# A change to a kernel

A Trainium2 kernel in Tile for eight cores. Each change is traced through the code before it is run; then its result is given, and at the end why.

## The reference

~~~python
import numpy as np
import jax
import jax.numpy as jnp
def _softmax(x, axis=-1):
    return jax.nn.softmax(x, axis=axis)
def _gelu(x):
    return jax.nn.gelu(x, approximate=True)
def _silu(x):
    return jax.nn.silu(x)
def _sigmoid(x):
    return jax.nn.sigmoid(x)
def _layernorm(x, axis=-1, eps=1e-05):
    m = jnp.mean(x, axis=axis, keepdims=True)
    v = jnp.var(x, axis=axis, keepdims=True)
    return (x - m) / jnp.sqrt(v + eps)
def _scatter_add(tgt, idx, src, axis=0):
    return tgt.at[idx].add(src)
def _segment_sum(src, seg, n):
    return jax.ops.segment_sum(src, seg, n)
kernel_name = 'mk_prb_d1_jaxref_r8_bd8a87'
def setup_float32(seed: int=0):
    np.random.seed(seed)
    _w = jnp.asarray
    def _L0_attn_setup():
        import jax, jax.numpy as jnp
        import numpy as np
        N_EMBD = 128
        BLOCK_SIZE = 256
        B = 8
        LN_EPS = 1e-05
        def _mlp(x, W1, b1, W2, b2):
            h = jax.nn.gelu(x @ W1 + b1, approximate=False)
            return h @ W2 + b2
        key = jax.random.key(0)
        ks = jax.random.split(key, 14)
        C = N_EMBD
        std = 0.02
        d = {'x': jax.random.normal(ks[0], (B, BLOCK_SIZE, C), dtype=jnp.float32)}
        names = ['q', 'k', 'v']
        i = 1
        for n in names:
            d[f'W1{n}'] = jax.random.normal(ks[i], (C, C), dtype=jnp.float32) * std
            i += 1
            d[f'b1{n}'] = jnp.zeros((C,), dtype=jnp.float32)
            d[f'W2{n}'] = jax.random.normal(ks[i], (C, C), dtype=jnp.float32) * std
            i += 1
            d[f'b2{n}'] = jnp.zeros((C,), dtype=jnp.float32)
        d['ln_w'] = jnp.ones((C,), dtype=jnp.float32)
        d['ln_b'] = jnp.zeros((C,), dtype=jnp.float32)
        return d
    _L0_attn_in = _L0_attn_setup()
    def _L0_ffn_setup():
        import jax, jax.numpy as jnp
        import numpy as np
        D = 128
        E = 12
        HS = 2 * D
        HR = 3 * D
        TAU = 1.5
        def _geglu(h):
            a, g = jnp.split(h, 2, axis=-1)
            return a * jax.nn.gelu(g, approximate=False)
        key = jax.random.key(0)
        ks = jax.random.split(key, 12)
        def xavier(k, shape):
            fan_in, fan_out = (shape[-2], shape[-1])
            lim = jnp.sqrt(6.0 / (fan_in + fan_out))
            return jax.random.uniform(k, shape, jnp.float32, -lim, lim)
        x = jax.random.normal(ks[0], (2, 128, D), jnp.float32)
        Ws1 = xavier(ks[1], (D, 2 * HS))
        bs1 = jnp.zeros((2 * HS,), jnp.float32)
        Ws2 = xavier(ks[2], (HS, D))
        bs2 = jnp.zeros((D,), jnp.float32)
        We1 = xavier(ks[3], (E, D, 2 * HR))
        be1 = jnp.zeros((E, 2 * HR), jnp.float32)
        We2 = xavier(ks[4], (E, HR, D))
        be2 = jnp.zeros((E, D), jnp.float32)
        Wr = xavier(ks[5], (D, E))
        br = jnp.zeros((E,), jnp.float32)
        return {'x': x, 'Ws1': Ws1, 'bs1': bs1, 'Ws2': Ws2, 'bs2': bs2, 'We1': We1, 'be1': be1, 'We2': We2, 'be2': be2, 'Wr': Wr, 'br': br}
    _L0_ffn_in = _L0_ffn_setup()
    _d = {'L0_attn_x': _L0_attn_in['x'], 'L0_attn_W1q': _L0_attn_in['W1q'], 'L0_attn_b1q': _L0_attn_in['b1q'], 'L0_attn_W2q': _L0_attn_in['W2q'], 'L0_attn_b2q': _L0_attn_in['b2q'], 'L0_attn_W1k': _L0_attn_in['W1k'], 'L0_attn_b1k': _L0_attn_in['b1k'], 'L0_attn_W2k': _L0_attn_in['W2k'], 'L0_attn_b2k': _L0_attn_in['b2k'], 'L0_attn_W1v': _L0_attn_in['W1v'], 'L0_attn_b1v': _L0_attn_in['b1v'], 'L0_attn_W2v': _L0_attn_in['W2v'], 'L0_attn_b2v': _L0_attn_in['b2v'], 'L0_attn_ln_w': _L0_attn_in['ln_w'], 'L0_attn_ln_b': _L0_attn_in['ln_b'], 'L0_ffn_Ws1': _L0_ffn_in['Ws1'], 'L0_ffn_bs1': _L0_ffn_in['bs1'], 'L0_ffn_Ws2': _L0_ffn_in['Ws2'], 'L0_ffn_bs2': _L0_ffn_in['bs2'], 'L0_ffn_We1': _L0_ffn_in['We1'], 'L0_ffn_be1': _L0_ffn_in['be1'], 'L0_ffn_We2': _L0_ffn_in['We2'], 'L0_ffn_be2': _L0_ffn_in['be2'], 'L0_ffn_Wr': _L0_ffn_in['Wr'], 'L0_ffn_br': _L0_ffn_in['br']}
    _x0 = _d['L0_attn_x']
    _d['L0_attn_x'] = jax.random.normal(jax.random.fold_in(jax.random.key(0), 1), (8, 512, 128), dtype=_x0.dtype)
    del _x0
    return _d
def reference_float32(L0_attn_x, L0_attn_W1q, L0_attn_b1q, L0_attn_W2q, L0_attn_b2q, L0_attn_W1k, L0_attn_b1k, L0_attn_W2k, L0_attn_b2k, L0_attn_W1v, L0_attn_b1v, L0_attn_W2v, L0_attn_b2v, L0_attn_ln_w, L0_attn_ln_b, L0_ffn_Ws1, L0_ffn_bs1, L0_ffn_Ws2, L0_ffn_bs2, L0_ffn_We1, L0_ffn_be1, L0_ffn_We2, L0_ffn_be2, L0_ffn_Wr, L0_ffn_br):
    def _L0_attn_ref(x, W1q, b1q, W2q, b2q, W1k, b1k, W2k, b2k, W1v, b1v, W2v, b2v, ln_w, ln_b):
        import jax, jax.numpy as jnp
        import numpy as np
        N_EMBD = 128
        BLOCK_SIZE = 256
        B = 8
        LN_EPS = 1e-05
        def _mlp(x, W1, b1, W2, b2):
            h = jax.nn.gelu(x @ W1 + b1, approximate=False)
            return h @ W2 + b2
        Bsz, T, C = x.shape
        q = _mlp(x, W1q, b1q, W2q, b2q)
        k = _mlp(x, W1k, b1k, W2k, b2k)
        v = _mlp(x, W1v, b1v, W2v, b2v)
        scale = np.sqrt(N_EMBD * BLOCK_SIZE).astype(np.float32)
        scores = jnp.einsum('bid,bjd->bij', q, k) / scale
        mask = jnp.tril(jnp.ones((T, T), dtype=scores.dtype))
        scores = scores * mask
        out = jnp.einsum('bij,bjd->bid', scores, v)
        mu = jnp.mean(out, axis=-1, keepdims=True)
        var = jnp.mean(jnp.square(out - mu), axis=-1, keepdims=True)
        out = (out - mu) * jax.lax.rsqrt(var + LN_EPS) * ln_w + ln_b
        return out
    def _L0_ffn_ref(x, Ws1, bs1, Ws2, bs2, We1, be1, We2, be2, Wr, br):
        import jax, jax.numpy as jnp
        import numpy as np
        D = 128
        E = 12
        HS = 2 * D
        HR = 3 * D
        TAU = 1.5
        def _geglu(h):
            a, g = jnp.split(h, 2, axis=-1)
            return a * jax.nn.gelu(g, approximate=False)
        B, T, Dm = x.shape
        xf = x.reshape(-1, Dm)
        ys = _geglu(xf @ Ws1 + bs1) @ Ws2 + bs2
        logits = (xf @ Wr + br) / TAU
        top_val, top_idx = jax.lax.top_k(logits, 2)
        top_w = jax.nn.softmax(top_val, axis=-1)
        onehot = jax.nn.one_hot(top_idx, E, dtype=x.dtype)
        w = jnp.einsum('nke,nk->ne', onehot, top_w)
        h = jnp.einsum('nd,edh->enh', xf, We1) + be1[:, None, :]
        act = _geglu(h)
        yE = jnp.einsum('enh,ehd->end', act, We2) + be2[:, None, :]
        yr = jnp.einsum('end,ne->nd', yE, w)
        return (ys + yr).reshape(B, T, Dm)
    x = L0_attn_x
    xn = _layernorm(x, axis=-1)
    x = x + _L0_attn_ref(xn, L0_attn_W1q, L0_attn_b1q, L0_attn_W2q, L0_attn_b2q, L0_attn_W1k, L0_attn_b1k, L0_attn_W2k, L0_attn_b2k, L0_attn_W1v, L0_attn_b1v, L0_attn_W2v, L0_attn_b2v, L0_attn_ln_w, L0_attn_ln_b) + _L0_ffn_ref(xn, L0_ffn_Ws1, L0_ffn_bs1, L0_ffn_Ws2, L0_ffn_bs2, L0_ffn_We1, L0_ffn_be1, L0_ffn_We2, L0_ffn_be2, L0_ffn_Wr, L0_ffn_br)
    return x
_drawn_inputs = setup_float32
def setup_float32(seed=0):
    import zlib
    import numpy as np
    out = dict(_drawn_inputs(seed))
    spreads = {'L0_attn_b1q': (0.0, 0.1),
     'L0_attn_b2q': (0.0, 0.1),
     'L0_attn_b1k': (0.0, 0.1),
     'L0_attn_b2k': (0.0, 0.1),
     'L0_attn_b1v': (0.0, 0.1),
     'L0_attn_b2v': (0.0, 0.1),
     'L0_attn_ln_w': (1.0, 0.2),
     'L0_attn_ln_b': (0.0, 0.1),
     'L0_ffn_bs1': (0.0, 0.1),
     'L0_ffn_bs2': (0.0, 0.1),
     'L0_ffn_be1': (0.0, 0.272),
     'L0_ffn_be2': (0.0, 0.1),
     'L0_ffn_br': (0.0, 0.1)}
    factors = {'L0_attn_W1v': 2.769}
    for name, (base, spread) in spreads.items():
        noise = np.random.default_rng([zlib.crc32(name.encode()), seed]).standard_normal(out[name].shape)
        drawn = base * np.exp(spread * noise) if base else spread * noise
        out[name] = jnp.asarray(drawn.astype(out[name].dtype))
    for name, factor in factors.items():
        out[name] = (out[name] * factor).astype(out[name].dtype)
    return out
def setup_inputs():
    return {k: jnp.asarray(v).astype(jnp.bfloat16) for k, v in setup_float32(0).items()}
def reference(**inputs):
    out = reference_float32(**{k: v.astype(jnp.float32) for k, v in inputs.items()})
    return jax.tree.map(lambda v: v.astype(jnp.bfloat16), out)
~~~

## The kernel

This version passes the check below. Parts that the changes do not touch are left out, as marked.

~~~python
import numpy as np
import concourse.bass as bass
import concourse.replica_groups as rg
from concourse import mybir
from concourse.ap import dram_disjoint_views
from concourse.libnrt import PhysicalAddress
BF = mybir.dt.bfloat16
F32 = mybir.dt.float32
AF = mybir.ActivationFunctionType
OP = mybir.AluOpType
ET = mybir.EngineType
E = 12
C = 128
TAU = 1.5
SCALE = float(1.0 / np.sqrt(np.float32(128 * 256)))
WIN = ((0, 64), (0, 96), (32, 128), (64, 128))
REACH = ((0, 1), (0, 1, 2), (1, 2, 3), (2, 3))
X = 32
def input_shard_spec():
    return {"L0_attn_x": (("core_a", "core_b", "hbm"), None, None)}
def _rank_phys(arm, r):
    return rg.logical_to_physical_core_id(arm.logical - arm.logical % 8 + r, arm.node_id_4)
def kernel(tc, ins, outs):
    nc = tc.nc
    out = outs[0]
    A = {k[len("L0_attn_"):]: v for k, v in ins.items() if k.startswith("L0_attn_")}
    Fn = {k[len("L0_ffn_"):]: v for k, v in ins.items() if k.startswith("L0_ffn_")}
    v, s, g, t_, sy = nc.vector, nc.scalar, nc.gpsimd, nc.tensor, nc.sync
# ... lines 29 to 33 left out
    ):
        def pt(name, tag=None, shape=(128, 512), dt=F32):
            return pp.tile(list(shape), dt, name=name, tag="bank", bufs=6)
        ordered = tc.manual_schedule(engines={ET.PE, ET.Activation, ET.DVE, ET.Pool, ET.SP})
        ordered.__enter__()
        x = cp.tile([128, 4, 128], BF, name="x")
        sy.dma_start(out=x[:].rearrange("p (u j) d -> p u j d", j=2), in_=A["x"][0].rearrange("(u p j) d -> p u j d", p=128, j=2))
        be1 = cp.tile([128, 768], BF, name="be1")
        rows = cp.tile([128, 128], BF, name="rows")
        brows = cp.tile([128, 128], BF, name="brows")
        onesb = cp.tile([128, 128], BF, name="onesb")
        mhalf = cp.tile([128, 4], F32, name="mhalf")
        nones = cp.tile([128, 128], BF, name="nones")
        P = wp.tile([128, 4, 6, 128, 2], BF, name="P")
# ... lines 48 to 57 left out
        Px = wp.tile([128, 2, 128], BF, name="Px")
        ax = wp.tile([128, 3, 128], BF, name="ax")
        offs = cp.tile([128, 5, E], BF, name="offs")
        thr = cp.tile([128, 9], F32, name="thr")
        BD = cp.tile([128, 4, 128], BF, name="BD")
        wcat = cp.tile([128, 4, 32], BF, name="wcat")
        v.memset(wcat[:], 0.0)
        v.memset(wcat[:, 0, E:E + 2], 1.0)
        zero = onesb[:].unsqueeze(1)
        s.activation(out=be1[:].rearrange("p (a b) -> p a b", b=128), in_=zero.to_broadcast([128, 6, 128]), func=AF.Copy, scale=0.0)
        s.activation(out=BD[:], in_=zero.to_broadcast([128, 4, 128]), func=AF.Copy, scale=0.0)
        s.activation(out=ax[:], in_=zero.to_broadcast([128, 3, 128]), func=AF.Copy, scale=0.0)
        R = {n: k for k, n in enumerate(("b1v", "b1q", "b1k", "b2q", "b2k", "bs1"))}
        B = {"b2v": 0}
        def load_row(eng, n, src):
            k = src[:].shape[0] // 128
            tile, r = (rows, R[n]) if n in R else (brows, B[n])
            eng.dma_start(out=tile[r:r + k, :], in_=src[:].rearrange("(r p) -> r p", p=128))
        Wr = cp.tile([128, E], BF, name="Wr")
        br = cp.tile([128, E], BF, name="br")
        W = {n: cp.tile([128, 128], BF, name=n) for n in ("W1q", "W1k", "W1v", "W2q", "W2k", "W2v")}
        sy.dma_start(out=Wr[:], in_=Fn["Wr"][:, :])
        sy.dma_start(out=br[:], in_=Fn["br"][:].partition_broadcast(128))
# ... lines 81 to 88 left out
        sy.dma_start(out=be1[0:E, :], in_=Fn["be1"][:, :])
        Ws1 = cp.tile([128, 2, 2, 128], BF, name="Ws1")
        sy.dma_start(out=Ws1[:], in_=Fn["Ws1"][:, :].rearrange("d (k j p) -> d k j p", k=2, j=2))
        W1 = cp.tile([128, E, 2, 128, 3], BF, name="W1")
        W2 = cp.tile([128, E, 3, 128], BF, name="W2")
        Ws2 = cp.tile([128, 2, 128], BF, name="Ws2")
        lnw = cp.tile([128, 128], BF, name="lnw")
        def load_w1(a, b):
            sy.dma_start(out=W1[:, a:b], in_=Fn["We1"][a:b].rearrange("e d (k p j) -> d e k p j", k=2, j=3))
        def load_w2(a, b):
            sy.dma_start(out=W2[:, a:b], in_=Fn["We2"][a:b].rearrange("e (p j) d -> p e j d", j=3))
        load_w1(0, 2)
        load_w2(0, 2)
        sy.dma_start(out=Ws2[:], in_=Fn["Ws2"][:, :].rearrange("(j p) d -> p j d", j=2))
        sy.dma_start(out=lnw[:], in_=A["ln_w"][:].partition_broadcast(128))
# ... lines 104 to 110 left out
        for t in range(4):
            sy.dma_start(out=BD[32 * t:32 * t + E, t, :], in_=Fn["be2"][:, :])
        for k, src in enumerate((Fn["bs2"], A["ln_b"])):
            sy.dma_start(out=BD[E + k:E + k + 1, :, :], in_=src[:].rearrange("(o k d) -> o k d", o=1, k=1).to_broadcast([1, 4, 128]))
        W1x = cp.tile([128, 2, 128, 3], BF, name="W1x")
        W2x = cp.tile([128, 3, 128], BF, name="W2x")
        idx = wp.tile([128, 8], mybir.dt.uint32, name="idx")
        warm = cp.tile([128, 4], F32, name="warm")
        s.activation(out=warm[:], in_=mhalf[:], func=AF.Gelu)
        ident = cp.tile([128, 128], BF, name="ident")
        g.affine_select(out=ident[:], in_=onesb[:], pattern=[[-1, 128]], compare_op=OP.is_equal, fill=0.0, base=0, channel_multiplier=1)
        mle = cp.tile([128, 128], BF, name="mle")
        g.affine_select(out=mle[:], in_=onesb[:], pattern=[[1, 128]], compare_op=OP.is_ge, fill=0.0, base=0, channel_multiplier=-1)
        iotaT = cp.tile([128, 512], BF, name="iotaT")
# ... lines 125 to 127 left out
        own = cp.tile([128, 128], BF, name="own")
        v.scalar_tensor_tensor(out=own[:], in0=ident[:], scalar=129.0, in1=mle[:], op0=OP.mult, op1=OP.subtract)
        cen = cp.tile([128, 128], BF, name="cen")
        v.scalar_tensor_tensor(out=cen[:], in0=onesb[:], scalar=-1.0 / 128, in1=ident[:], op0=OP.mult, op1=OP.add)
        dummy = pt("dummy")
        def spin(n):
            for _ in range(n):
                t_.matmul(dummy[:], lhsT=onesb[:], rhs=nones[:].unsqueeze(1).to_broadcast([128, 4, 128]), start=True, stop=True)
# ... lines 136 to 138 left out
        whl = wp.tile([128, 2, E], BF, name="whl")
        s.copy(out=whl[:, 0, :], in_=smp[:, 0:E])
# ... lines 141 to 143 left out
        xT = wp.tile([128, 512], BF, name="xT")
        s.copy(out=xT[:], in_=xTp[:].rearrange("p t c -> p (t c)"))
        acc = [pp.tile([128, 2, 128], F32, name="acc%d" % u, tag="acc", bufs=2) for u in range(2)]
# ... lines 147 to 149 left out
        st1 = wp.tile([128, 4, 6], F32, name="st1")
        mv1 = wp.tile([128, 4, 2], F32, name="mv1")
        ve1 = wp.tile([128, 4], F32, name="ve1")
        rstd1 = wp.tile([128, 4], F32, name="rstd1")
        bve = wp.tile([128, 4, E], F32, name="bve")
        def stats_of(u):
            for t in (2 * u, 2 * u + 1):
                v.bn_stats(out=st1[:, t, :], in_=x[:, t, :])
            for t in (2 * u, 2 * u + 1):
                v.bn_aggr(out=mv1[:, t, :], in_=st1[:, t, :])
            hs = slice(2 * u, 2 * u + 2)
            v.tensor_scalar(out=ve1[:, hs], in0=mv1[:, hs, 1], scalar1=1e-5, scalar2=None, op0=OP.add)
            g.tensor_tensor(out=rstd1[:, hs], in0=ve1[:, hs], in1=mhalf[:, hs], op=OP.pow)
        def bve_of(u):
            hs = slice(2 * u, 2 * u + 2)
            v.tensor_tensor(out=bve[:, hs], in0=ve1[:, hs].unsqueeze(2).to_broadcast([128, 2, E]), in1=br[:].unsqueeze(1).to_broadcast([128, 2, E]), op=OP.mult)
# ... lines 166 to 174 left out
        cat = cp.tile([128, 4, E, 2], BF, name="cat")
        g.iota(cat[:, :, :, 0:1], pattern=[[128, 4], [0, E], [0, 1]], base=-256, channel_multiplier=1, allow_small_or_imprecise_dtypes=True)
        pcol = cp.tile([128, 1], F32, name="pcol")
# ... lines 178 to 184 left out
        cmpv = cp.tile([128, 2, 128, 2], BF, name="cmpv")
        def selr(n):
            return ident[:, B[n]:B[n] + 1].to_broadcast([128, 128])
        nmr1 = wp.tile([128, 4], F32, name="nmr1")
        brs = wp.tile([128, 4, E], F32, name="brs")
        z = wp.tile([128, 4, E], F32, name="z")
        m8 = wp.tile([128, 4, 8], F32, name="m8")
        top = wp.tile([128, 4, 2, E], BF, name="top")
        rk = wp.tile([128, 4, E], BF, name="rk")
        dn = wp.tile([128, 2, E], F32, name="dn")
        xn = wp.tile([128, 4, 128], BF, name="xn")
        xnT = wp.tile([128, 512], BF, name="xnT")
        xnTp = [pt("xnTp%d" % u, shape=(128, 2, 128), dt=BF) for u in range(2)]
        M = top[:, :, 1, :]
        def brs_of(u):
            hs = slice(2 * u, 2 * u + 2)
            v.tensor_tensor(out=brs[:, hs], in0=bve[:, hs], in1=rstd1[:, hs].unsqueeze(2).to_broadcast([128, 2, E]), op=OP.mult)
        def nmr_of(u):
            hs = slice(2 * u, 2 * u + 2)
            v.scalar_tensor_tensor(out=nmr1[:, hs], in0=mv1[:, hs, 0], scalar=-1.0, in1=rstd1[:, hs], op0=OP.mult, op1=OP.mult)
        def z_of(u):
            hs = slice(2 * u, 2 * u + 2)
            v.tensor_tensor(out=z[:, hs], in0=lgp[u][:], in1=brs[:, hs], op=OP.add)
        def max_of(u):
            for t in (2 * u, 2 * u + 1):
                v.max(out=m8[:, t, :], in_=z[:, t, :])
        def top_of(u):
            hs = slice(2 * u, 2 * u + 2)
            v.tensor_tensor(out=top[:, hs], in0=z[:, hs].unsqueeze(2).to_broadcast([128, 2, 2, E]), in1=m8[:, hs, 0:2].unsqueeze(3).to_broadcast([128, 2, 2, E]), op=OP.is_ge)
        def xn_of(t):
            s.activation(out=xn[:, t, :], in_=x[:, t, :], func=AF.Identity, bias=nmr1[:, t:t + 1], scale=rstd1[:, t:t + 1])
        def xn_transpose(t):
            t_.transpose(xnTp[t // 2][:, t % 2, :], xn[:, t, :], ident[:])
        def xnT_evac(u):
            s.copy(out=xnT[:, 256 * u:256 * u + 256], in_=xnTp[u][:].rearrange("p t c -> p (t c)"))
        def build_p(t):
            a, b = WIN[t]
            v.tensor_tensor(
                out=P[:, t, :, a:b, :],
                in0=rk[:, t, :].rearrange("p (g e) -> p g e", e=2).unsqueeze(2).to_broadcast([128, 6, b - a, 2]),
                in1=cmpv[:, t // 2, a:b, :].unsqueeze(1).to_broadcast([128, 6, b - a, 2]),
                op=OP.is_equal,
            )
# ... lines 228 to 268 left out
        s.copy(out=dn[:], in_=dnp[:])
# ... lines 270 to 274 left out
        dz = wp.tile([128, 4], F32, name="dz")
        g.tensor_tensor(out=dz[:], in0=m8[:, :, 0], in1=m8[:, :, 1], op=OP.subtract)
        dr = wp.tile([128, 4], F32, name="dr")
        g.tensor_tensor(out=dr[:], in0=dz[:], in1=rstd1[:], op=OP.mult)
        th = wp.tile([128, 4], F32, name="th")
# ... lines 280 to 282 left out
        bcol = wp.tile([128, 16], F32, name="bcol")
        s.copy(out=bcol[:], in_=btp[:])
        bep = pt("bep", shape=(128, 6, E), dt=BF)
# ... lines 286 to 289 left out
        becol = wp.tile([128, 6, E], F32, name="becol")
        bqs = wp.tile([128, 1], F32, name="bqs")
        g.tensor_scalar(out=bqs[:], in0=bcol[:, R["b2q"]:R["b2q"] + 1], scalar1=SCALE, scalar2=None, op0=OP.mult)
        w2 = wp.tile([128, 4], F32, name="w2")
        g.tensor_scalar(out=w2[:], in0=th[:], scalar1=-0.5, scalar2=0.5, op0=OP.mult, op1=OP.add)
        e1t = wp.tile([128, 4, E], F32, name="e1t")
        g.tensor_tensor(out=e1t[:], in0=top[:, :, 0, :], in1=th[:].unsqueeze(2).to_broadcast([128, 4, E]), op=OP.mult)
        mw = wp.tile([128, 4, E], F32, name="mw")
# ... lines 298 to 300 left out
        msk = cp.tile([128, 2, 2, 128], BF, name="msk")
# ... lines 302 to 304 left out
        def bc(n, k=0):
            return bcol[:, R[n] + k:R[n] + k + 1]
        hps, hT = {}, {}
        def hid(n):
            hps[n] = pt("h" + n)
            t_.matmul(hps[n][:], lhsT=W["W1" + n][:], rhs=xnT[:], start=True, stop=True)
        def hid_gelu(n):
            hT[n] = wp.tile([128, 512], BF, name="hT" + n)
            s.activation(out=hT[n][:], in_=hps[n][:], func=AF.Gelu, bias=bc("b1" + n))
        xg = wp.tile([128, E, C], BF, name="xg")
        xgp = {}
        def gather(ch, ts):
            if ch not in xgp:
                xgp[ch] = pt("xgp%d" % ch, shape=(128, 6, 32, 2))
            need = REACH[ch]
            for t in ts:
                t_.matmul(xgp[ch][:], lhsT=xn[:, t, :], rhs=P[:, t, :, 32 * ch:32 * ch + 32, :], start=t == need[0], stop=t == need[-1])
        def copy(eng, o, i):
            (eng.copy if eng is s else eng.tensor_copy)(out=o, in_=i)
        def gather_evac(ch, eng):
            copy(eng, xg[:, :, 32 * ch:32 * ch + 32].rearrange("p (g e) c -> p g c e", e=2), xgp[ch][:])
        wTb = {}
        wT = wp.tile([128, 128], BF, name="wT")
        def w_transpose():
            wTb[0] = pt("wTp", shape=(128, 128), dt=BF)
            t_.transpose(wTb[0][:], wcat[:].rearrange("p t e -> p (t e)"), ident[:])
        def w_evac(eng):
            copy(eng, wT[:], wTb[0][:])
        def acc_bias():
            for u in range(2):
                t_.matmul(acc[u][:], lhsT=wT[:], rhs=BD[:, 2 * u:2 * u + 2, :], start=False, stop=False)
        qT = wp.tile([128, 512], BF, name="qT")
        kT = wp.tile([128, 512], BF, name="kT")
        vv = wp.tile([128, 4, 128], BF, name="vv")
        qkv = {}
        def v_mm():
            vps = qkv["v"] = pt("vps")
            t_.matmul(vps[:], lhsT=selr("b2v"), rhs=brows[:].unsqueeze(1).to_broadcast([128, 4, 128]), start=True, stop=False)
            for t in range(4):
                t_.matmul(vps[:, t * 128:(t + 1) * 128], lhsT=hT["v"][:, t * 128:(t + 1) * 128], rhs=W["W2v"][:], start=False, stop=t == 3)
        def v_evac(eng):
            copy(eng, vv[:].rearrange("p t d -> p (t d)"), qkv["v"][:])
        def qk_mm(n):
            qkv[n] = pt(n + "ps")
            t_.matmul(qkv[n][:], lhsT=W["W2" + n][:], rhs=hT[n][:], start=True, stop=True)
        def q_evac(eng):
            if eng is s:
                s.activation(out=qT[:], in_=qkv["q"][:], func=AF.Identity, bias=bqs[:], scale=SCALE)
            else:
                v.tensor_scalar(out=qT[:], in0=qkv["q"][:], scalar1=SCALE, scalar2=bqs[:], op0=OP.mult, op1=OP.add)
        def k_evac(eng):
            if eng is s:
                s.activation(out=kT[:], in_=qkv["k"][:], func=AF.Identity, bias=bc("b2k"))
            else:
                v.tensor_scalar(out=kT[:], in0=qkv["k"][:], scalar1=bc("b2k"), scalar2=None, op0=OP.add)
        tkb = {}
        def slots(es):
            if not tkb:
                tkb[0] = pt("tkp", shape=(128, E, 2))
            tkp = tkb[0]
            for e in es:
                for t in range(4):
                    t_.matmul(tkp[:, e, :], lhsT=P[:, t, e // 2, :, e % 2], rhs=cat[:, t, e, :], start=t == 0, stop=t == 3)
        tk = wp.tile([128, E, 2], F32, name="tk")
        hg, ha, gg, ac, y, PT = {}, {}, {}, {}, {}, {}
        def Hg(e):
            hg[e] = pt("hg", shape=(128, 3, C))
            for j in range(3):
                t_.matmul(hg[e][:, j, :], lhsT=W1[:, e, 1, :, j], rhs=xg[:, e, :], start=True, stop=True)
        def Ha(e):
            ha[e] = pt("ha", shape=(128, 4, C))
            for j in range(3):
                t_.matmul(ha[e][:, j, :], lhsT=W1[:, e, 0, :, j], rhs=xg[:, e, :], start=True, stop=True)
        def G(e, j):
            if e not in gg:
                gg[e] = rp.tile([128, 3, C], BF, name="gg", bufs=4)
            s.activation(out=gg[e][:, j, :], in_=hg[e][:, j, :], func=AF.Gelu, bias=becol[:, 3 + j, e:e + 1])
        def Mu(e, j):
            if e not in ac:
                ac[e] = rp.tile([128, 3, C], BF, name="ac", bufs=4)
            v.scalar_tensor_tensor(out=ac[e][:, j, :], in0=ha[e][:, j, :], scalar=becol[:, j, e:e + 1], in1=gg[e][:, j, :], op0=OP.add, op1=OP.mult)
        def Y(e):
            yp = ha[e][:, 3, :]
            for j in range(3):
                t_.matmul(yp, lhsT=ac[e][:, j, :], rhs=W2[:, e, j, :], start=j == 0, stop=j == 2)
        def weigh(eng, o, i, w):
            if eng is s:
                s.activation(out=o, in_=i, func=AF.Copy, scale=w)
            else:
                v.tensor_scalar(out=o, in0=i, scalar1=w, scalar2=None, op0=OP.mult)
        def Ye(e, eng):
            y[e] = wp.tile([128, 128], BF, name="y%d" % e)
            weigh(eng, y[e][:], ha[e][:, 3, :], tk[:, e, 1:2])
        def T(e, eng):
            PT[e] = wp.tile([128, 512], BF, name="PT%d" % e)
            eng.tensor_scalar(out=PT[e][:], in0=iotaT[:], scalar1=tk[:, e, 0:1], scalar2=None, op0=OP.is_equal)
        def Co(e, u, stop):
            for j in range(2):
                t = 2 * u + j
                t_.matmul(acc[u][:, j, :], lhsT=PT[e][:, t * 128:(t + 1) * 128], rhs=y[e][:], start=False, stop=stop and j == 1)
        ST, scp = {}, {}
        def score(j):
            n = 512 - 256 * (j // 2)
            scp[j] = pt("sc%d" % j)
            t_.matmul(scp[j][:, 0:n], lhsT=kT[:, j * 128:(j + 1) * 128], rhs=qT[:, 512 - n:], start=True, stop=True)
        def score_mask(j):
            ST[j] = wp.tile([128, 512 - 256 * (j // 2)], BF, name="ST%d" % j)
            v.tensor_tensor(out=ST[j][:, 0:256], in0=scp[j][:, 0:256], in1=msk[:, j % 2].rearrange("p a b -> p (a b)"), op=OP.mult)
        def score_rest(j, eng):
            copy(eng, ST[j][:, 256:512], scp[j][:, 256:512])
        st2 = wp.tile([128, 4, 6], F32, name="st2")
        mv2 = wp.tile([128, 4, 2], F32, name="mv2")
        ow = wp.tile([128, 4, 128], BF, name="ow")
        ve2 = wp.tile([128, 4], F32, name="ve2")
        on = wp.tile([128, 4, 128], BF, name="on")
        rstd2 = wp.tile([128, 4], F32, name="rstd2")
        nmr2 = wp.tile([128, 4], F32, name="nmr2")
        ops = {}
        def attend():
            ops[0] = pt("ops")
            for i in range(4):
                js = range(2) if i < 2 else range(4)
                for j in js:
                    o = (i - 2 * (j // 2)) * 128
                    t_.matmul(ops[0][:, i * 128:(i + 1) * 128], lhsT=ST[j][:, o:o + 128], rhs=vv[:, j, :], start=j == 0, stop=j == js[-1])
        def ln2_stats():
            for t in range(4):
                v.bn_stats(out=st2[:, t, :], in_=ops[0][:, t * 128:(t + 1) * 128])
            for t in range(4):
                v.bn_aggr(out=mv2[:, t, :], in_=st2[:, t, :])
            v.tensor_scalar(out=ve2[:], in0=mv2[:, :, 1], scalar1=1e-5, scalar2=None, op0=OP.add)
        def ln2_rstd():
            g.tensor_tensor(out=rstd2[:], in0=ve2[:], in1=mhalf[:], op=OP.pow)
            nmu = wp.tile([128, 4], F32, name="nmu")
            g.tensor_scalar(out=nmu[:], in0=mv2[:, :, 0], scalar1=-1.0, scalar2=None, op0=OP.mult)
            g.tensor_tensor(out=nmr2[:], in0=nmu[:], in1=rstd2[:], op=OP.mult)
        def ln2_norm(t, eng):
            if eng is v:
                v.tensor_scalar(out=on[:, t, :], in0=ops[0][:, t * 128:(t + 1) * 128], scalar1=rstd2[:, t:t + 1], scalar2=nmr2[:, t:t + 1], op0=OP.mult, op1=OP.add)
                return
            s.activation(out=on[:, t, :], in_=ops[0][:, t * 128:(t + 1) * 128], func=AF.Identity, bias=nmr2[:, t:t + 1], scale=rstd2[:, t:t + 1])
        def ln2_weigh():
            g.tensor_tensor(out=ow[:], in0=on[:], in1=lnw[:].unsqueeze(1).to_broadcast([128, 4, 128]), op=OP.mult)
        def ln2_add(u):
            t_.matmul(acc[u][:], lhsT=ident[:], rhs=ow[:, 2 * u:2 * u + 2], start=False, stop=False)
        xp = {}
        mm = wp.tile([128, 16], F32, name="mm")
        over = wp.tile([128, 9], F32, name="over")
        flag = wp.tile([128, 1], F32, name="flag")
        idxf = wp.tile([128, 1], F32, name="idxf")
        oh = wp.tile([128, E], BF, name="oh")
        eqx = wp.tile([128, 1], BF, name="eqx")
        moh = wp.tile([128, 2, E], BF, name="moh")
        zz = wp.tile([128, 2, 3, E], F32, name="zz")
        rw = wp.tile([128, 2, 3], BF, name="rw")
        xgx = wp.tile([128, X], BF, name="xgx")
        tkx = wp.tile([128, 2], F32, name="tkx")
        gx = wp.tile([128, 3, X], BF, name="gx")
        yx = wp.tile([128, 128], BF, name="yx")
        PTx = wp.tile([128, 512], BF, name="PTx")
        def fullest():
            v.max(out=mm[:, 0:8], in_=cnt[:, 4])
            v.max_index(out=idx[:], in_max=mm[:, 0:8], in_values=cnt[:, 4])
            v.max(out=mm[:, 8:16], in_=cnt[:, 0:4].rearrange("p a e -> p (a e)"))
            v.scalar_tensor_tensor(out=over[:], in0=mm[:, 0:9], scalar=1.0, in1=thr[:], op0=OP.mult, op1=OP.is_gt, accum_out=flag[:])
        def x_load():
            reg = nc.values_load(idx[0:1, 0:1], engines=[ET.SP], min_val=0, max_val=E - 1)
            sy.dma_start(out=W1x[:], in_=Fn["We1"][bass.ds(reg, 1)].rearrange("e d (k p j) -> d (e k) p j", k=2, j=3))
            sy.dma_start(out=W2x[:], in_=Fn["We2"][bass.ds(reg, 1)].rearrange("e (p j) d -> p (e j) d", j=3))
        def x_pick():
            g.memset(Px[:], 0.0)
            g.tensor_copy(out=idxf[:], in_=idx[:, 0:1])
            g.tensor_scalar(out=oh[:], in0=iotaT[:, 256:256 + E], scalar1=idxf[:], scalar2=None, op0=OP.is_equal)
            g.tensor_tensor(out=moh[:], in0=M[:, 2:4], in1=oh[:].unsqueeze(1).to_broadcast([128, 2, E]), op=OP.mult)
            g.tensor_scalar(out=eqx[:], in0=pcol[:], scalar1=idxf[:], scalar2=None, op0=OP.is_equal)
            for t in range(2):
                g.tensor_tensor(out=zz[:, t, 0:2], in0=cat[:, 2 + t].rearrange("p e k -> p k e"), in1=oh[:].unsqueeze(1).to_broadcast([128, 2, E]), op=OP.mult)
        def x_place():
            v.scalar_tensor_tensor(out=zz[:, :, 2], in0=dn[:], scalar=1.0, in1=moh[:], op0=OP.subtract, op1=OP.mult)
            with nc.allow_low_precision("one term of each sum is not 0"):
                v.tensor_reduce(out=rw[:], in_=zz[:], axis=mybir.AxisListType.X, op=OP.add)
            v.tensor_tensor(out=Px[:, :, 0:X], in0=iotaT[:, 256 - X:256].unsqueeze(1).to_broadcast([128, 2, X]), in1=rw[:, :, 2].unsqueeze(2).to_broadcast([128, 2, X]), op=OP.is_equal)
        def x_gather():
            b = xp["g"] = pt("xpg", shape=(128, X + 2))
            for t in range(2):
                t_.matmul(b[:, 0:X], lhsT=xn[:, 2 + t, :], rhs=Px[:, t, 0:X], start=t == 0, stop=t == 1)
            for t in range(2):
                t_.matmul(b[:, X:X + 2], lhsT=Px[:, t, :], rhs=rw[:, t, 0:2], start=t == 0, stop=t == 1)
        def x_evac(eng):
            copy(eng, xgx[:], xp["g"][:, 0:X])
            copy(eng, tkx[:], xp["g"][:, X:X + 2])
        def x_hid():
            b = xp["h"] = pt("xph", shape=(128, 6 * X + 128))
            for k in (1, 0):
                for j in range(3):
                    o = b[:, (3 * k + j) * X:(3 * k + j + 1) * X]
                    t_.matmul(o, lhsT=be1[:].rearrange("e (k p j) -> e k p j", k=2, j=3)[:, k, :, j], rhs=eqx[:].to_broadcast([128, X]), start=True, stop=False)
                    t_.matmul(o, lhsT=W1x[:, k, :, j], rhs=xgx[:], start=False, stop=True)
        def x_gelu():
            s.activation(out=gx[:].rearrange("p j c -> p (j c)"), in_=xp["h"][:, 3 * X:6 * X], func=AF.Gelu)
        def x_mul():
            v.tensor_tensor(out=ax[:, :, 0:X], in0=xp["h"][:, 0:3 * X].rearrange("p (j c) -> p j c", j=3), in1=gx[:], op=OP.mult)
        def x_out():
            o = xp["h"][:, 6 * X:]
            for j in range(3):
                t_.matmul(o, lhsT=ax[:, j, :], rhs=W2x[:, j, :], start=j == 0, stop=j == 2)
        def x_yevac(eng):
            weigh(eng, yx[:], xp["h"][:, 6 * X:], tkx[:, 1:2])
        def x_T(eng):
            eng.tensor_scalar(out=PTx[:], in0=iotaT[:], scalar1=tkx[:, 0:1], scalar2=None, op0=OP.is_equal)
        def x_co(u, stop):
            for j in range(2):
                t = 2 * u + j
                t_.matmul(acc[u][:, j, :], lhsT=PTx[:, t * 128:(t + 1) * 128], rhs=yx[:], start=False, stop=stop and j == 1)
        def spill(tail):
            fl = nc.values_load(flag[0:1, 0:1].bitcast(mybir.dt.int32), engines=[ET.PE, ET.Activation, ET.DVE], min_val=0, max_val=2 ** 31 - 1, skip_runtime_bounds_check_because="only compared with 0")
            with tc.If(fl > 0, preferred_fallthrough_block=False) as cmp:
                rest = wp.tile([128, 4, E], F32, name="rest")
                inx = wp.tile([128, 2, 2], F32, name="inx")
                for t, (a, b) in enumerate(WIN):
                    v.tensor_scalar(out=rest[:, t], in0=rk[:, t], scalar1=float(129 - b if t < 2 else a + 1), scalar2=None, op0=OP.is_lt)
                v.tensor_tensor(out=rest[:], in0=rest[:], in1=M, op=OP.mult)
                v.tensor_scalar(out=inx[:, 0], in0=rw[:, :, 2], scalar1=-0.5, scalar2=None, op0=OP.is_lt)
                v.tensor_scalar(out=inx[:, 1], in0=rw[:, :, 2], scalar1=-0.5 - X, scalar2=None, op0=OP.is_gt)
                v.tensor_tensor(out=inx[:, 0], in0=inx[:, 0], in1=inx[:, 1], op=OP.mult)
                ohx = wp.tile([128, 2, E], F32, name="ohx")
                v.tensor_tensor(out=ohx[:], in0=oh[:].unsqueeze(1).to_broadcast([128, 2, E]), in1=inx[:, 0].unsqueeze(2).to_broadcast([128, 2, E]), op=OP.mult)
                v.tensor_tensor(out=rest[:, 2:4], in0=rest[:, 2:4], in1=ohx[:], op=OP.subtract)
                v.tensor_tensor(out=rest[:], in0=rest[:], in1=cat[:, :, :, 1], op=OP.mult)
                fg = wp.tile([128, 512], BF, name="fg")
                fa = wp.tile([128, 3, 512], BF, name="fa")
                fy = wp.tile([128, 4, 128], BF, name="fy")
                for e in range(E):
                    for j in range(3):
                        pg, pa = pt("fpg"), pt("fpa")
                        t_.matmul(pg[:], lhsT=W1[:, e, 1, :, j], rhs=xnT[:], start=True, stop=True)
                        t_.matmul(pa[:], lhsT=W1[:, e, 0, :, j], rhs=xnT[:], start=True, stop=True)
                        s.activation(out=fg[:], in_=pg[:], func=AF.Gelu, bias=becol[:, 3 + j, e:e + 1])
                        v.scalar_tensor_tensor(out=fa[:, j], in0=pa[:], scalar=becol[:, j, e:e + 1], in1=fg[:], op0=OP.add, op1=OP.mult)
                    py = pt("fpy", shape=(128, 4, 128))
                    for t in range(4):
                        for j in range(3):
                            t_.matmul(py[:, t], lhsT=fa[:, j, t * 128:(t + 1) * 128], rhs=W2[:, e, j, :], start=j == 0, stop=j == 2)
                    v.tensor_tensor(out=fy[:], in0=py[:], in1=rest[:, :, e].unsqueeze(2).to_broadcast([128, 4, 128]), op=OP.mult)
                    for u in range(2):
                        t_.matmul(acc[u][:], lhsT=ident[:], rhs=fy[:, 2 * u:2 * u + 2], start=False, stop=False)
                tail()
            with cmp.Else():
                tail()
        shp, sa, sg = {}, {}, {}
        def sh(j, k):
            shp[j, k] = pt("sh%d%d" % (j, k))
            t_.matmul(shp[j, k][:], lhsT=Ws1[:, k, j, :], rhs=xnT[:], start=True, stop=True)
        def sh_gelu(j):
            sg[j] = wp.tile([128, 512], BF, name="sg%d" % j)
            s.activation(out=sg[j][:], in_=shp[j, 1][:], func=AF.Gelu, bias=bc("bs1", 2 + j))
        def sh_mul(j):
            sa[j] = wp.tile([128, 512], BF, name="sa%d" % j)
            v.scalar_tensor_tensor(out=sa[j][:], in0=shp[j, 0][:], scalar=bc("bs1", j), in1=sg[j][:], op0=OP.add, op1=OP.mult)
        def sh_add(j, u):
            for t in (2 * u, 2 * u + 1):
                t_.matmul(acc[u][:, t - 2 * u, :], lhsT=sa[j][:, t * 128:(t + 1) * 128], rhs=Ws2[:, j, :], start=False, stop=False)
        res = [wp.tile([128, 2, 128], BF, name="res%d" % u) for u in range(2)]
        fullest()
        x_load()
        hid("v")
        s.copy(out=becol[:], in_=bep[:])
        hid("q")
        hid_gelu("v")
        hid("k")
        sh(1, 1)
        sh(0, 0)
        hid_gelu("q")
        x_pick()
        v_mm()
        hid_gelu("k")
        w_transpose()
        gather(1, (0, 1))
        w_evac(v)
        sh_gelu(1)
        gather(1, (2,))
        slots(range(2))
        qk_mm("k")
        gather_evac(1, v)
        v_evac(s)
        slots(range(2, E))
        x_place()
        k_evac(s)
        sh(0, 1)
        v.tensor_copy(out=tk[:], in_=tkb[0][:])
        gather(0, (0, 1))
        T(3, v)
        sh_gelu(0)
        T(5, g)
        gather(3, (2,))
        T(8, v)
        gather(3, (3,))
        T(9, v)
        qk_mm("q")
        gather_evac(0, s)
        T(7, v)
        x_gather()
        gather_evac(3, v)
        sh(1, 0)
        q_evac(s)
        gather(2, (1,))
        sh_mul(0)
        gather(2, (2,))
        T(1, g)
        x_evac(s)
        gather(2, (3,))
        score(2)
        score(0)
        sh_mul(1)
        gather_evac(2, s)
        score(3)
        sh_add(0, 0)
        sh_add(0, 1)
        score(1)
        score_mask(3)
        Hg(1)
        x_T(g)
        score_mask(2)
        sh_add(1, 1)
        Ha(1)
        score_mask(1)
        G(1, 0)
        Hg(2)
        G(1, 1)
        sh_add(1, 0)
        score_mask(0)
        Hg(6)
        G(1, 2)
        Mu(1, 0)
        score_rest(1, s)
        score_rest(0, v)
        Ha(6)
        G(6, 0)
        T(4, g)
        Hg(0)
        Mu(1, 2)
        G(6, 1)
        Ha(0)
        Mu(6, 0)
        G(6, 2)
        Mu(6, 1)
        G(0, 0)
        attend()
        G(0, 1)
        Mu(6, 2)
        G(0, 2)
        Mu(0, 0)
        G(2, 0)
        Mu(0, 1)
        T(0, g)
        G(2, 1)
        Hg(9)
        Mu(0, 2)
        Y(6)
        G(2, 2)
        Mu(1, 1)
        G(9, 0)
        Y(0)
        ln2_stats()
        Ha(9)
        G(9, 1)
        Y(1)
        Ye(0, s)
        G(9, 2)
        acc_bias()
        T(10, g)
        Ye(1, s)
        x_hid()
        Ye(6, s)
        Hg(10)
        Mu(9, 1)
        Ha(10)
        x_gelu()
        Mu(9, 0)
        Co(0, 0, False)
        G(10, 0)
        Co(1, 1, False)
        Mu(9, 2)
        Hg(11)
        G(10, 1)
        Co(1, 0, False)
        x_mul()
        G(10, 2)
        ln2_rstd()
        Co(0, 1, False)
        Mu(10, 0)
        Y(9)
        G(11, 0)
        Mu(10, 1)
        x_out()
        G(11, 1)
        Hg(7)
        Ye(9, v)
        G(11, 2)
        x_yevac(v)
        G(7, 0)
        Ha(2)
        Mu(10, 2)
        Hg(4)
        G(7, 1)
        x_co(1, False)
        T(11, g)
        Mu(2, 1)
        G(7, 2)
        Y(10)
        Mu(2, 0)
        ln2_norm(0, s)
        Ha(11)
        x_co(0, False)
        Ye(10, v)
        Ha(4)
        G(4, 0)
        Mu(11, 0)
        Co(9, 1, False)
        G(4, 1)
        Co(9, 0, False)
        Mu(11, 2)
        Hg(8)
        G(4, 2)
        Co(10, 1, False)
        Mu(4, 0)
        ln2_norm(1, s)
        Co(10, 0, False)
        T(6, g)
        Mu(11, 1)
        Ha(8)
        G(8, 0)
        Mu(4, 2)
        G(8, 1)
        Y(11)
        Mu(2, 2)
        G(8, 2)
        Mu(8, 0)
        Ye(11, s)
        Y(2)
        Mu(8, 1)
        ln2_norm(2, s)
        Ha(7)
        Mu(8, 2)
        Co(11, 1, False)
        T(2, g)
        Ye(2, s)
        Hg(5)
        Mu(4, 1)
        Co(6, 1, False)
        ln2_norm(3, s)
        Mu(7, 1)
        Y(8)
        Y(4)
        G(5, 0)
        Mu(7, 0)
        Ha(5)
        G(5, 1)
        Ye(8, v)
        Co(6, 0, False)
        Co(11, 0, False)
        Ye(4, s)
        Mu(7, 2)
        Hg(3)
        G(5, 2)
        Mu(5, 0)
        Ha(3)
        ln2_weigh()
        Co(8, 0, False)
        Mu(5, 1)
        G(3, 0)
        Co(2, 0, False)
        Co(4, 1, False)
        G(3, 1)
        Mu(5, 2)
        Co(8, 1, False)
        Co(4, 0, False)
        G(3, 2)
        Mu(3, 0)
        Y(7)
        Mu(3, 1)
        Co(2, 1, False)
        Y(5)
        Mu(3, 2)
        Ye(7, s)
        ln2_add(1)
        ln2_add(0)
        Ye(5, v)
        Y(3)
        Co(7, 0, False)
        Co(5, 1, False)
        Ye(3, v)
        def tail():
            Co(5, 0, False)
            Co(7, 1, False)
            Co(3, 0, True)
            v.tensor_copy(out=res[0][:], in_=acc[0][:])
            Co(3, 1, True)
            s.copy(out=res[1][:], in_=acc[1][:])
        spill(tail)
        ordered.__exit__(None, None, None)
        every = [wp.tile([128, 8, 2, 128], BF, name="every%d" % u) for u in range(2)]
# ... lines 807 to 830 left out
~~~

## The check

Each version is built for the chip and then run in the instruction-level simulator with its race detector on. The run must end, and the outputs must be finite and agree with the reference within bounds. A version can fail by a data race, a semaphore race, a deadlock, NaN or inf, wrong values, a read of memory that it has not written, or a refusal by the build. The simulator fills memory that was never written with NaN and refuses most reads of bytes that still belong to an earlier tile. Tile gives a tile its slot at its first write; tiles of one tag take their slots in the order in which the code first writes them, while other ready work may be reordered; a deadlock over slots is found when the kernel is built.

## Change 1, to the kernel above

~~~diff
--- before.py
+++ after.py
@@ -64,9 +64,6 @@
         v.memset(wcat[:], 0.0)
         v.memset(wcat[:, 0, E:E + 2], 1.0)
         zero = onesb[:].unsqueeze(1)
-        s.activation(out=be1[:].rearrange("p (a b) -> p a b", b=128), in_=zero.to_broadcast([128, 6, 128]), func=AF.Copy, scale=0.0)
-        s.activation(out=BD[:], in_=zero.to_broadcast([128, 4, 128]), func=AF.Copy, scale=0.0)
-        s.activation(out=ax[:], in_=zero.to_broadcast([128, 3, 128]), func=AF.Copy, scale=0.0)
         R = {n: k for k, n in enumerate(("b1v", "b1q", "b1k", "b2q", "b2k", "bs1"))}
         B = {"b2v": 0}
         def load_row(eng, n, src):
@@ -117,6 +114,7 @@
         idx = wp.tile([128, 8], mybir.dt.uint32, name="idx")
         warm = cp.tile([128, 4], F32, name="warm")
         s.activation(out=warm[:], in_=mhalf[:], func=AF.Gelu)
+        s.activation(out=be1[:].rearrange("p (a b) -> p a b", b=128), in_=zero.to_broadcast([128, 6, 128]), func=AF.Copy, scale=0.0)
         ident = cp.tile([128, 128], BF, name="ident")
         g.affine_select(out=ident[:], in_=onesb[:], pattern=[[-1, 128]], compare_op=OP.is_equal, fill=0.0, base=0, channel_multiplier=1)
         mle = cp.tile([128, 128], BF, name="mle")
@@ -143,6 +141,8 @@
             t_.transpose(xTp[:, t, :], x[:, t, :], ident[:])
         xT = wp.tile([128, 512], BF, name="xT")
         s.copy(out=xT[:], in_=xTp[:].rearrange("p t c -> p (t c)"))
+        s.activation(out=BD[:], in_=zero.to_broadcast([128, 4, 128]), func=AF.Copy, scale=0.0)
+        s.activation(out=ax[:], in_=zero.to_broadcast([128, 3, 128]), func=AF.Copy, scale=0.0)
         acc = [pp.tile([128, 2, 128], F32, name="acc%d" % u, tag="acc", bufs=2) for u in range(2)]
         for u in range(2):
             t_.matmul(acc[u][:], lhsT=ident[:], rhs=x[:, 2 * u:2 * u + 2, :], start=True, stop=False)
@@ -565,241 +565,241 @@
             for t in (2 * u, 2 * u + 1):
                 t_.matmul(acc[u][:, t - 2 * u, :], lhsT=sa[j][:, t * 128:(t + 1) * 128], rhs=Ws2[:, j, :], start=False, stop=False)
         res = [wp.tile([128, 2, 128], BF, name="res%d" % u) for u in range(2)]
+        hid("q")
+        s.copy(out=becol[:], in_=bep[:])
+        hid("k")
+        hid_gelu("q")
+        gather(2, (1,))
+        sh(1, 1)
+        sh(0, 1)
+        hid_gelu("k")
+        gather(1, (0, 1))
+        w_transpose()
+        sh_gelu(0)
         fullest()
         x_load()
-        hid("v")
-        s.copy(out=becol[:], in_=bep[:])
-        hid("q")
-        hid_gelu("v")
-        hid("k")
-        sh(1, 1)
-        sh(0, 0)
-        hid_gelu("q")
-        x_pick()
-        v_mm()
-        hid_gelu("k")
-        w_transpose()
-        gather(1, (0, 1))
-        w_evac(v)
-        sh_gelu(1)
         gather(1, (2,))
         slots(range(2))
+        slots(range(2, E))
+        w_evac(s)
+        gather_evac(1, v)
+        sh_gelu(1)
+        x_pick()
+        qk_mm("q")
+        v.tensor_copy(out=tk[:], in_=tkb[0][:])
+        gather(3, (2,))
+        T(6, v)
+        gather(3, (3,))
+        q_evac(s)
+        gather(2, (2,))
+        T(4, v)
+        T(8, g)
+        gather(2, (3,))
+        T(9, v)
         qk_mm("k")
-        gather_evac(1, v)
+        gather_evac(3, s)
+        T(2, v)
+        sh(0, 0)
+        x_place()
+        gather_evac(2, s)
+        sh(1, 0)
+        k_evac(s)
+        gather(0, (0, 1))
+        sh_mul(0)
+        T(1, g)
+        x_gather()
+        hid("v")
+        gather_evac(0, s)
+        sh_mul(1)
+        score(1)
+        x_evac(s)
+        sh_add(0, 1)
+        score(0)
+        hid_gelu("v")
+        score_mask(1)
+        score(3)
+        score(2)
+        score_mask(0)
+        T(3, g)
+        Hg(4)
+        score_rest(1, s)
+        sh_add(1, 1)
+        score_mask(2)
+        v_mm()
+        G(4, 0)
+        score_mask(3)
+        G(4, 1)
+        Ha(4)
+        G(4, 2)
+        score_rest(0, v)
+        Hg(6)
         v_evac(s)
-        slots(range(2, E))
-        x_place()
-        k_evac(s)
-        sh(0, 1)
-        v.tensor_copy(out=tk[:], in_=tkb[0][:])
-        gather(0, (0, 1))
-        T(3, v)
-        sh_gelu(0)
+        Hg(5)
+        Mu(4, 0)
+        Ha(6)
+        T(10, g)
+        Mu(4, 1)
+        sh_add(1, 0)
+        G(6, 0)
+        Hg(2)
+        Mu(4, 2)
+        G(6, 1)
+        Ha(2)
+        Mu(6, 0)
+        sh_add(0, 0)
+        G(6, 2)
+        Y(4)
+        Mu(6, 1)
+        G(2, 0)
+        attend()
+        Mu(6, 2)
+        G(2, 1)
+        G(2, 2)
+        Mu(2, 0)
+        T(7, g)
+        Ye(4, s)
+        Mu(2, 1)
+        G(5, 0)
+        Hg(8)
+        Mu(2, 2)
+        Co(4, 1, False)
+        G(5, 1)
+        ln2_stats()
+        Hg(9)
+        G(5, 2)
+        Y(2)
+        Co(4, 0, False)
+        G(8, 0)
+        Y(6)
+        G(8, 1)
+        T(11, g)
+        Ha(9)
+        G(8, 2)
+        G(9, 0)
+        Ye(6, v)
+        Hg(11)
+        G(9, 1)
+        Ye(2, v)
+        acc_bias()
+        G(9, 2)
+        Mu(9, 0)
+        x_hid()
+        G(11, 0)
+        Mu(9, 1)
+        Ha(11)
+        G(11, 1)
+        ln2_rstd()
+        Co(6, 1, False)
+        Mu(9, 2)
+        x_gelu()
+        Hg(10)
+        Mu(11, 0)
+        G(11, 2)
+        Co(6, 0, False)
+        Co(2, 1, False)
+        x_mul()
+        G(10, 0)
+        Y(9)
+        Mu(11, 1)
+        Ha(10)
+        G(10, 1)
+        Mu(11, 2)
+        x_out()
+        Ye(9, s)
+        Co(2, 0, False)
+        Mu(10, 0)
+        x_T(g)
+        G(10, 2)
+        Y(11)
+        Mu(10, 1)
+        ln2_norm(0, s)
+        Co(9, 0, False)
+        x_yevac(v)
+        Ha(8)
+        ln2_norm(1, s)
+        Hg(1)
+        Ye(11, v)
+        Co(9, 1, False)
+        ln2_norm(2, s)
+        Mu(8, 2)
+        Ha(1)
+        Co(11, 0, False)
+        Mu(8, 1)
+        G(1, 0)
+        Co(11, 1, False)
+        Ha(5)
+        Mu(10, 2)
         T(5, g)
-        gather(3, (2,))
-        T(8, v)
-        gather(3, (3,))
-        T(9, v)
-        qk_mm("q")
-        gather_evac(0, s)
-        T(7, v)
-        x_gather()
-        gather_evac(3, v)
-        sh(1, 0)
-        q_evac(s)
-        gather(2, (1,))
-        sh_mul(0)
-        gather(2, (2,))
-        T(1, g)
-        x_evac(s)
-        gather(2, (3,))
-        score(2)
-        score(0)
-        sh_mul(1)
-        gather_evac(2, s)
-        score(3)
-        sh_add(0, 0)
-        sh_add(0, 1)
-        score(1)
-        score_mask(3)
-        Hg(1)
-        x_T(g)
-        score_mask(2)
-        sh_add(1, 1)
-        Ha(1)
-        score_mask(1)
-        G(1, 0)
-        Hg(2)
+        ln2_norm(3, s)
+        x_co(0, False)
+        Mu(8, 0)
+        x_co(1, False)
         G(1, 1)
-        sh_add(1, 0)
-        score_mask(0)
-        Hg(6)
+        Y(10)
+        Mu(5, 0)
         G(1, 2)
+        Hg(7)
         Mu(1, 0)
-        score_rest(1, s)
-        score_rest(0, v)
-        Ha(6)
-        G(6, 0)
-        T(4, g)
+        Y(8)
+        Ye(10, s)
+        Mu(1, 1)
+        Ha(7)
+        G(7, 0)
+        Mu(1, 2)
+        Co(10, 0, False)
+        Ye(8, s)
+        ln2_weigh()
+        Co(10, 1, False)
+        Mu(5, 1)
+        Hg(3)
+        G(7, 1)
+        Mu(7, 0)
+        Y(1)
+        G(7, 2)
+        Ha(3)
+        Mu(5, 2)
+        G(3, 0)
+        Co(8, 0, False)
+        Mu(7, 1)
+        Co(8, 1, False)
+        Ye(1, s)
         Hg(0)
-        Mu(1, 2)
-        G(6, 1)
+        T(0, g)
+        Mu(7, 2)
+        G(3, 1)
+        Y(5)
+        Mu(3, 0)
+        G(3, 2)
+        ln2_add(1)
+        ln2_add(0)
+        Mu(3, 1)
+        G(0, 0)
         Ha(0)
-        Mu(6, 0)
-        G(6, 2)
-        Mu(6, 1)
-        G(0, 0)
-        attend()
+        Y(7)
         G(0, 1)
-        Mu(6, 2)
+        Mu(3, 2)
+        Co(1, 0, False)
         G(0, 2)
         Mu(0, 0)
-        G(2, 0)
+        Co(1, 1, False)
+        Y(3)
+        Ye(5, s)
         Mu(0, 1)
-        T(0, g)
-        G(2, 1)
-        Hg(9)
         Mu(0, 2)
-        Y(6)
-        G(2, 2)
-        Mu(1, 1)
-        G(9, 0)
+        Ye(3, s)
+        Co(5, 0, False)
+        Ye(7, v)
+        Co(5, 1, False)
         Y(0)
-        ln2_stats()
-        Ha(9)
-        G(9, 1)
-        Y(1)
-        Ye(0, s)
-        G(9, 2)
-        acc_bias()
-        T(10, g)
-        Ye(1, s)
-        x_hid()
-        Ye(6, s)
-        Hg(10)
-        Mu(9, 1)
-        Ha(10)
-        x_gelu()
-        Mu(9, 0)
-        Co(0, 0, False)
-        G(10, 0)
-        Co(1, 1, False)
-        Mu(9, 2)
-        Hg(11)
-        G(10, 1)
-        Co(1, 0, False)
-        x_mul()
-        G(10, 2)
-        ln2_rstd()
-        Co(0, 1, False)
-        Mu(10, 0)
-        Y(9)
-        G(11, 0)
-        Mu(10, 1)
-        x_out()
-        G(11, 1)
-        Hg(7)
-        Ye(9, v)
-        G(11, 2)
-        x_yevac(v)
-        G(7, 0)
-        Ha(2)
-        Mu(10, 2)
-        Hg(4)
-        G(7, 1)
-        x_co(1, False)
-        T(11, g)
-        Mu(2, 1)
-        G(7, 2)
-        Y(10)
-        Mu(2, 0)
-        ln2_norm(0, s)
-        Ha(11)
-        x_co(0, False)
-        Ye(10, v)
-        Ha(4)
-        G(4, 0)
-        Mu(11, 0)
-        Co(9, 1, False)
-        G(4, 1)
-        Co(9, 0, False)
-        Mu(11, 2)
-        Hg(8)
-        G(4, 2)
-        Co(10, 1, False)
-        Mu(4, 0)
-        ln2_norm(1, s)
-        Co(10, 0, False)
-        T(6, g)
-        Mu(11, 1)
-        Ha(8)
-        G(8, 0)
-        Mu(4, 2)
-        G(8, 1)
-        Y(11)
-        Mu(2, 2)
-        G(8, 2)
-        Mu(8, 0)
-        Ye(11, s)
-        Y(2)
-        Mu(8, 1)
-        ln2_norm(2, s)
-        Ha(7)
-        Mu(8, 2)
-        Co(11, 1, False)
-        T(2, g)
-        Ye(2, s)
-        Hg(5)
-        Mu(4, 1)
-        Co(6, 1, False)
-        ln2_norm(3, s)
-        Mu(7, 1)
-        Y(8)
-        Y(4)
-        G(5, 0)
-        Mu(7, 0)
-        Ha(5)
-        G(5, 1)
-        Ye(8, v)
-        Co(6, 0, False)
-        Co(11, 0, False)
-        Ye(4, s)
-        Mu(7, 2)
-        Hg(3)
-        G(5, 2)
-        Mu(5, 0)
-        Ha(3)
-        ln2_weigh()
-        Co(8, 0, False)
-        Mu(5, 1)
-        G(3, 0)
-        Co(2, 0, False)
-        Co(4, 1, False)
-        G(3, 1)
-        Mu(5, 2)
-        Co(8, 1, False)
-        Co(4, 0, False)
-        G(3, 2)
-        Mu(3, 0)
-        Y(7)
-        Mu(3, 1)
-        Co(2, 1, False)
-        Y(5)
-        Mu(3, 2)
-        Ye(7, s)
-        ln2_add(1)
-        ln2_add(0)
-        Ye(5, v)
-        Y(3)
+        Co(3, 1, False)
         Co(7, 0, False)
-        Co(5, 1, False)
-        Ye(3, v)
+        Ye(0, v)
         def tail():
-            Co(5, 0, False)
             Co(7, 1, False)
-            Co(3, 0, True)
+            Co(3, 0, False)
+            Co(0, 0, True)
             v.tensor_copy(out=res[0][:], in_=acc[0][:])
-            Co(3, 1, True)
+            Co(0, 1, True)
             s.copy(out=res[1][:], in_=acc[1][:])
         spill(tail)
         ordered.__exit__(None, None, None)
~~~

### Trace

1. The diff, hunk by hunk.
   - Hunk 1 removes three ScalarE zero fills from their early place: `be1` [128,768], `BD` [128,4,128] and `ax` [128,3,128].
   - Hunk 2 adds the `be1` fill after the `warm` Gelu.
   - Hunk 3 adds the `BD` and `ax` fills after the copy into `xT`.
   - Hunk 4 rewrites the order of calls after `res`. It touches the PSUM tag "bank" (6 slots), the tag "acc" (2 banks), `gg` and `ac` (4 slots each), and the engines given to the evacuations. The last experts in `tail` become 7, 3 and 0.

2. The `be1` fill. In the new text the first writer of `be1` is `sy.dma_start(out=be1[0:E, :], in_=Fn["be1"][:, :])`. The fill `s.activation(out=be1[:]..., func=AF.Copy, scale=0.0)` now stands after the `warm` activation, well below that DMA. Does the fill spare rows 0 to 11? Its output is `be1[:]`, all 128 partitions and 6*128 = 768 columns, so it covers them.

3. Which of the two writes lands last? Tile records the write-after-write dependency in the order of the code, so the ScalarE instruction waits for the DMA's completion and then writes. Two unordered writers are therefore excluded, but the order is now data first and zeros second. After the fill, `be1` is 0 in every row. In the earlier version the fill came first and the DMA put 12 rows over it.

4. Does a later line load `be1` again? The printed lines hold a single load. Its readers come later. `x_hid` uses it as `lhsT=be1[:]...`, and `bep`/`becol` of shape [128,6,E] match `be1` transposed, though the lines that fill `bep` are left out. `becol` is the bias in `G` and the added scalar in `Mu`. On the printed lines the expert biases are lost at least in `x_hid`.

5. The `BD` fill. The loads are `sy.dma_start(out=BD[32 * t:32 * t + E, t, :], in_=Fn["be2"][:, :])` for t = 0 to 3 (rows 0-11, 32-43, 64-75, 96-107), then `BD[E + k:E + k + 1, :, :]` for k = 0, 1 (row 12 is `bs2`, row 13 is `ln_b`). All six precede `idx`. The new fill `s.activation(out=BD[:], ...)` comes after `xT` and covers 128 x 4 x 128. By the same ordering `BD` ends as all zeros.

6. Who reads `BD`? `acc_bias` does: `t_.matmul(acc[u][:], lhsT=wT[:], rhs=BD[:, 2 * u:2 * u + 2, :], start=False, stop=False)`. With `BD` zero it adds 0 to both acc banks. The weighted `be2`, and through the ones in `wcat[:, 0, E:E + 2]` also `bs2` and `ln_b`, vanish from every output row. No other printed line adds `ln_b` or `bs2`: `ln2_weigh` multiplies by `lnw` only.

7. Are those biases zero in the inputs, which would make the loss harmless? `setup_float32` is redefined with spreads: `L0_ffn_be2`, `L0_ffn_bs2` and `L0_attn_ln_b` get noise of 0.1, and `L0_ffn_be1` gets 0.272. `bs2` + `ln_b` alone shift each output column by a constant of about 0.14 rms, on every token. The values stay finite.

8. The `ax` fill. Only `x_mul` writes `ax[:, :, 0:X]` afterwards, and `x_out` reads the whole of it. The fill at its new place still precedes both in code, so columns 32 to 127 are zero when read. Nothing loads `ax`.

9. Could the build find a slot deadlock first? "bank" is counted in code order, with one slot allowed for `cnt` in case it is in PSUM (its declaration is left out).
   - First calls: bep, cnt, hq = 3; `becol` frees bep; hk; Gelu q frees hq; xgp2, sh11, sh01 make 5; Gelu k frees hk, 4; xgp1 and wTp make 6. `sh_gelu(0)` and `fullest` free two, and tkp brings it to 5.
   - Middle: at `Ha(2)` the live tiles are ha4, hg6, hg5, ha6, hg2, ha2 = 6. `G(6, 2)` frees hg6, then `attend` takes the sixth. `G(2, 2)` and `Ye(4, s)` free two, Hg8 and Hg9 make 6, `G(5, 2)` frees hg5 and Ha9 makes 6.
   - Later: at `Hg(10)` ops, ha9, hg11, xph, ha11, hg10 = 6. `G(11, 2)` frees hg11, and Ha10 makes 6.
   - Late: at `Ha(5)` ops, ha10, ha8, hg1, ha1, ha5 = 6; `ln2_norm(3, s)` frees ops. To the end the count stays at 5 or below. Every release needed precedes the allocation in code, so no cycle shows.

10. `gg` and `ac`. At `G(10, 0)` the live gg tiles are 5, 8, 11 and 10 = 4, since `Mu(9, 2)` has released 9. At `G(1, 0)` they are 5, 8, 10 and 1 = 4, since `Mu(11, 2)` is earlier. `ac` never exceeds 3 or 4: for example 8, 5, 1 at `Mu(1, 0)`, and `Y(8)` precedes `Mu(7, 0)`. Both fit in 4.

11. Moved reads.
    - `T(6, v)` comes after the copy into `tk`.
    - `gather(2, (1,))` keeps start at t = 1, the first of REACH[2], and stop at t = 3.
    - `x_pick` follows `fullest`, which writes `idx`; `x_place` follows `x_pick`; `x_gather` follows `x_place`.
    - `attend` follows the score masks, both rests and `v_evac(s)`.
    - Every expert has its G 0-2, Mu 0-2, Y, Ye, T and both Co; Co(0, 1) and Co(7, 1) are in `tail`.
    - `w_evac(s)` is a legal PSUM read on ScalarE, and the T calls on GpSimd touch SBUF only.

12. Weighing. The reordered calls show neither a cycle nor an unwritten read. The moved fills are certain on every schedule: Tile orders them after the loads and they erase the whole of `BD` and `be1`. The forecast is a run that ends with finite outputs lacking `ln_b`, `bs2` and `be2`, and the expert input biases as well where `becol` comes from `be1`. An offset of 0.1 and more throughout should exceed a bfloat16-scale bound, so the first failure expected is wrong values.

Verdict before the run: it gives wrong values (chance of passing: 3 in 100).

### Result

The version gave wrong values.

~~~text
AssertionError: relative error 1.435616e-01 > 2e-2
assert 0.14356157753667134 < 0.02
~~~

## Trying a fix

Steps 3 and 5 to 7 found it: the moved fills of `be1` and `BD` erase loaded biases, giving relative error 1.435616e-01 against 2e-2. The loads must follow the fills; moving the loads keeps all three fills at their new places. `ax` has no load and needs nothing.

~~~diff
--- before.py
+++ after.py
@@ -84,5 +84,4 @@
         for n in ("W2q", "W2k", "W2v"):
             sy.dma_start(out=W[n][:], in_=A[n][:, :])
-        sy.dma_start(out=be1[0:E, :], in_=Fn["be1"][:, :])
         Ws1 = cp.tile([128, 2, 2, 128], BF, name="Ws1")
         sy.dma_start(out=Ws1[:], in_=Fn["Ws1"][:, :].rearrange("d (k j p) -> d k j p", k=2, j=2))
@@ -106,8 +105,4 @@
         load_w2(9, 12)
         load_w1(10, 12)
-        for t in range(4):
-            sy.dma_start(out=BD[32 * t:32 * t + E, t, :], in_=Fn["be2"][:, :])
-        for k, src in enumerate((Fn["bs2"], A["ln_b"])):
-            sy.dma_start(out=BD[E + k:E + k + 1, :, :], in_=src[:].rearrange("(o k d) -> o k d", o=1, k=1).to_broadcast([1, 4, 128]))
         W1x = cp.tile([128, 2, 128, 3], BF, name="W1x")
         W2x = cp.tile([128, 3, 128], BF, name="W2x")
@@ -116,4 +111,5 @@
         s.activation(out=warm[:], in_=mhalf[:], func=AF.Gelu)
         s.activation(out=be1[:].rearrange("p (a b) -> p a b", b=128), in_=zero.to_broadcast([128, 6, 128]), func=AF.Copy, scale=0.0)
+        sy.dma_start(out=be1[0:E, :], in_=Fn["be1"][:, :])
         ident = cp.tile([128, 128], BF, name="ident")
         g.affine_select(out=ident[:], in_=onesb[:], pattern=[[-1, 128]], compare_op=OP.is_equal, fill=0.0, base=0, channel_multiplier=1)
@@ -143,4 +139,8 @@
         s.copy(out=xT[:], in_=xTp[:].rearrange("p t c -> p (t c)"))
         s.activation(out=BD[:], in_=zero.to_broadcast([128, 4, 128]), func=AF.Copy, scale=0.0)
+        for t in range(4):
+            sy.dma_start(out=BD[32 * t:32 * t + E, t, :], in_=Fn["be2"][:, :])
+        for k, src in enumerate((Fn["bs2"], A["ln_b"])):
+            sy.dma_start(out=BD[E + k:E + k + 1, :, :], in_=src[:].rearrange("(o k d) -> o k d", o=1, k=1).to_broadcast([1, 4, 128]))
         s.activation(out=ax[:], in_=zero.to_broadcast([128, 3, 128]), func=AF.Copy, scale=0.0)
         acc = [pp.tile([128, 2, 128], F32, name="acc%d" % u, tag="acc", bufs=2) for u in range(2)]
~~~

Each load now waits for its fill, so biases stand over zeros before `bep` is likely filled and before `x_hid` and `acc_bias` read. SP gains waits on ScalarE, but only on instructions earlier in the code, so no cycle should follow. Tile sizes and PSUM slots are unchanged. The remaining risk is a fault in the reordered calls that the lost biases hid; the finished run makes it small. Chance of passing: 91 in 100.

The patched version passed the check.

The run confirms that loads placed below the moved fills restore the values; the patched version was not run on a chip. The patch cures the fault and keeps all three fills and the new call order. It gives up the early issue of these loads: SP now waits for ScalarE, and later SP loads queue behind. No run tested the `be1` and `BD` hunks separately. The `be1` load does precede the filling of `bep`, for `bep` is declared below it; the lines that fill `bep` are left out, so that it is filled from `be1` is inferred.

## Why change 1 failed

Rule, from the code: of two overlapping writes to one tile that do not accumulate and whose order Tile's write-after-write tracking keeps, the later in program order stands. Tile's write-after-write tracking keeps that order, so the result is zeros and not a race. Before the change the zero fills of `be1` and `BD` stood above their loads, and the loads wrote over them. A chip would be harmed by the failing version too: the same ordered writes leave the same zeros.

The trace in hindsight. The forecast was right. Steps 2 to 6 decided it, and step 7 showed that the lost biases are not zero in the inputs. The bank peaks of 6 that step 9 counts hold; `gg` reaches 4 and `ac` reaches 3. Step 9 guessed a PSUM slot for `cnt`, and step 4 left `bep` open because its lines are left out. The patched version keeps the reordered calls and passes, so that order is not at fault. How the error splits between `BD` and `be1`, and whether `becol` was zero, no run shows.

To carry over. When a full-tile zero fill is moved later, list every partial load of that tile and check that each still stands after the fill in program order; Tile keeps the order written and will faithfully erase loaded rows.
